# A change to a kernel

A Trainium2 kernel in Tile. Each change is traced through the code before it is run; then its result is given, and at the end why.

## The inputs

The reference program's inputs, by name, type and shape:

~~~text
x: float32 [2, 1024, 256]
ctx_1024: float32 [2, 77, 256]
mask_Bx1xSxS2_bk1: bool [2, 1, 1024, 77]
mask_Bx1xSxS2_ik1: int32 [2, 1, 1024, 77]
mask_BxSxS2_ik1: int32 [2, 1024, 77]
mask_BxS2_bf1: bool [2, 77]
L0_xattn_Wq: float32 [256, 256]
L0_xattn_bq: float32 [256]
L0_xattn_Wk: float32 [256, 256]
L0_xattn_bk: float32 [256]
L0_xattn_Wv: float32 [256, 256]
L0_xattn_bv: float32 [256]
L0_xattn_Wo: float32 [256, 256]
L0_xattn_bo: float32 [256]
L0_ffn_gate_w: float32 [8, 256]
L0_ffn_gate_b: float32 [8]
L0_ffn_expert_w: float32 [8, 256, 256]
L0_ffn_expert_b: float32 [8, 256]
L1_xattn_wq: float32 [256, 256]
L1_xattn_wk: float32 [256, 256]
L1_xattn_wv: float32 [256, 256]
L1_xattn_wo: float32 [256, 256]
L1_xattn_bo: float32 [256]
L1_ffn_rhs: float32 [256, 256]
L2_xattn_gamma: float32 [256]
L2_xattn_beta: float32 [256]
L2_ffn_gate_weight: float32 [8, 256]
L2_ffn_e_score_correction_bias: float32 [8]
L2_ffn_gate_proj: float32 [8, 128, 256]
L2_ffn_up_proj: float32 [8, 128, 256]
L2_ffn_down_proj: float32 [8, 256, 128]
L3_xattn_Wq: float32 [256, 1024]
L3_xattn_Wk: float32 [256, 256]
L3_xattn_Wv: float32 [256, 256]
L3_xattn_Wo: float32 [1024, 256]
L3_xattn_rel_pos_bias: float32 [16, 768]
L3_ffn_router_w: float32 [256, 8]
L3_ffn_router_b: float32 [8]
L3_ffn_w1: float32 [8, 256, 1024]
L3_ffn_b1: float32 [8, 1024]
L3_ffn_w2: float32 [8, 1024, 256]
L3_ffn_b2: float32 [8, 256]
L3_ffn_ow1: float32 [256, 1024]
L3_ffn_ob1: float32 [1024]
L3_ffn_ow2: float32 [1024, 256]
L3_ffn_ob2: float32 [256]
~~~

## The kernel

This version passes the check below. Parts that the changes do not touch are left out, as marked.

~~~python
from contextlib import ExitStack
import concourse.bass as bass
import concourse.tile as tile
from concourse import bass_isa, mybir
from concourse._compat import with_exitstack
F32 = mybir.dt.float32
BF16 = mybir.dt.bfloat16
U8 = mybir.dt.uint8
I32 = mybir.dt.int32
U32 = mybir.dt.uint32
AF = mybir.ActivationFunctionType
ALU = mybir.AluOpType
AX = mybir.AxisListType
PSUM = bass.MemoryType.PSUM
DRAM = bass.MemoryType.DRAM
P = 128
D = 256
KC = D // P
NB, S = 2, 1024
NT = NB * S
G, J = 4, 4
GT = P * J
L = 77
H = 16
HD = 16
E = 8
CAP = 320
HID = 1024
INTER = 128
RELW = S + L - 1
MAXREL = 768
EPS = 1e-5
MASKED = -1e30
MAGIC = 12582912.0
C_ID, C_TRI, C_BLK16, C_BLK64, C_EYE8, C_LT8, C_LT4, C_E320, C_TRASH, C_HEAD, C_END = (
    0, 128, 256, 264, 266, 330, 394, 410, 418, 434, 474
)
NCH = -(-8 * L // P)
@with_exitstack
def tile_layers(ctx: ExitStack, tc: tile.TileContext, a: dict, out: bass.AP):
    nc = tc.nc
    cp = ctx.enter_context(tc.tile_pool(name="const", bufs=1))
    xp = ctx.enter_context(tc.tile_pool(name="xs", bufs=1))
    wp = ctx.enter_context(tc.tile_pool(name="w", bufs=6))
    work = ctx.enter_context(tc.tile_pool(name="work", bufs=2))
    st = ctx.enter_context(tc.tile_pool(name="st", bufs=3))
    ps1 = ctx.enter_context(tc.tile_pool(name="ps1", bufs=1, space=PSUM))
    pst = ctx.enter_context(tc.tile_pool(name="pst", bufs=2, space=PSUM))
    psr = ctx.enter_context(tc.tile_pool(name="psr", bufs=1, space=PSUM))
    dp = ctx.enter_context(tc.tile_pool(name="dram", bufs=1, space=DRAM))
    ps2 = ctx.enter_context(tc.tile_pool(name="ps2", bufs=2, space=PSUM))
    def pbig(name):
        return ps2.tile([P, 2, 512], F32, tag="p2", name=name)
    turn = [0]
    def pone(name):
        turn[0] += 1
        pool, tag = ((ps1, "p1"), (pst, "pt"))[turn[0] % 2]
        return pool.tile([P, 512], F32, tag=tag, name=name)
    def pmid(name):
        return ps1.tile([P, 512], F32, tag="p1", name=name)
    def pside(name):
        return psr.tile([P, 512], F32, tag="pr", name=name)
    def pturn(name):
        return pst.tile([P, 512], F32, tag="pt", name=name)
    cst = cp.tile([P, C_END], F32, name="cst")
    nc.sync.dma_start(cst, a["consts"])
    ident = cst[:, C_ID : C_ID + P]
    xs = []
    for g in range(G):
        xg = xp.tile([P, J, D], F32, name=f"x{g}")
# ... lines 71 to 75 left out
    ctxT = cp.tile([P, KC, NB, L], F32, name="ctxT")
    nc.sync.dma_start(ctxT, a["ctxT"].rearrange("(c p) b k -> p c b k", p=P))
    ctxn = cp.tile([L, NB, D], F32, name="ctxn")
    nc.sync.dma_start(ctxn, a["ctxn"].rearrange("b k d -> k b d"))
    neghalf = cp.tile([P, J], F32, name="neghalf")
    nc.gpsimd.memset(neghalf, -0.5)
    identb = cp.tile([P, P], BF16, name="identb")
    nc.vector.tensor_copy(identb, ident)
    ones = cp.tile([P, P], F32, name="ones")
    nc.gpsimd.memset(ones, 1.0)
    def rowvec(name, n=D, parts=P):
        t = cp.tile([parts, n], F32, name=f"r_{name}")
        nc.sync.dma_start(t, a[name].partition_broadcast(parts))
        return t
    def weight(shape, name):
        return wp.tile(shape, F32, tag="w", name=name)
    def load_square(dst, name):
        nc.sync.dma_start(dst, a[name].rearrange("(c p) n -> p c n", p=P))
    def layernorm(x, out_tile, name, apply=nc.vector):
        stats = st.tile([P, J, 6], F32, tag="bns", name=f"bns_{name}")
        mv = st.tile([P, J, 2], F32, tag="mv", name=f"mv_{name}")
        rstd = st.tile([P, J], F32, tag="rstd", name=f"rstd_{name}")
        for j in range(J):
            nc.vector.bn_stats(stats[:, j, :], x[:, j, :])
            nc.vector.bn_aggr(mv[:, j, :], stats[:, j, :])
        nc.gpsimd.tensor_scalar(rstd, mv[:, :, 1], EPS, None, ALU.add)
        nc.gpsimd.tensor_tensor(rstd, rstd, neghalf, ALU.pow)
        for j in range(J):
            apply.tensor_scalar(
                out_tile[:, j, :], x[:, j, :], mv[:, j, 0:1], rstd[:, j : j + 1],
                ALU.subtract, ALU.mult,
            )
    def normed(g, name, transposed=True, apply=nc.vector):
        xn = work.tile([P, J, D], F32, tag="xn", name=f"xn_{name}")
        layernorm(xs[g], xn, name, apply)
        if not transposed:
            return xn, None
        xnT = work.tile([P, KC, GT], F32, tag="xnT", name=f"xnT_{name}")
        pt = pbig(f"pxnT_{name}")
        for c in range(KC):
            for j in range(J):
                nc.tensor.transpose(
                    pt[:, c, j * P : (j + 1) * P], xn[:, j, c * P : (c + 1) * P], ident
                )
            if c == 0:
                nc.scalar.copy(xnT[:, c, :], pt[:, c, :])
            else:
                nc.vector.tensor_copy(xnT[:, c, :], pt[:, c, :])
        return xn, xnT
    def small_logits(xnT, w, name):
        pl = pone(f"pl_{name}")[:, : J * E].rearrange("p (j e) -> p j e", e=E)
        for j in range(J):
            for kc in range(KC):
                nc.tensor.matmul(
                    pl[:, j, :], xnT[:, kc, j * P : (j + 1) * P], w[:, kc, :],
                    start=(kc == 0), stop=(kc == KC - 1),
                )
        return pl
    def top_mask(v, n, k, name):
        lt = cst[:, C_LT8 : C_LT8 + 64] if n == 8 else cst[:, C_LT4 : C_LT4 + 16]
        lt = lt.rearrange("p (e i) -> p e i", i=n).unsqueeze(1).to_broadcast([P, J, n, n])
        other = v.unsqueeze(2).to_broadcast([P, J, n, n])
        this = v.unsqueeze(3).to_broadcast([P, J, n, n])
        gt = st.tile([P, J, n, n], F32, tag="tm_gt", name=f"gt_{name}")
        eq = st.tile([P, J, n, n], F32, tag="tm_eq", name=f"eq_{name}")
        rank = st.tile([P, J, n], F32, tag="tm_rank", name=f"rank_{name}")
        for j in range(J):
            nc.vector.tensor_tensor(gt[:, j], other[:, j], this[:, j], ALU.is_gt)
            nc.vector.tensor_tensor(eq[:, j], other[:, j], this[:, j], ALU.is_equal)
            nc.vector.tensor_tensor(eq[:, j], eq[:, j], lt[:, j], ALU.mult)
        nc.vector.tensor_tensor(gt, gt, eq, ALU.add)
        nc.vector.tensor_reduce(rank, gt, AX.X, ALU.add)
        m = st.tile([P, J, n], F32, tag="tm_m", name=f"m_{name}")
        nc.vector.tensor_scalar(m, rank, float(k), None, ALU.is_lt)
        return m
    def bc(v, n):
        return v.unsqueeze(len(v.shape)).to_broadcast([*v.shape, n])
    def load_mask(pool, name):
        t = pool.tile([P, G, J * L], a[name].dtype, name=name)
        nc.sync.dma_start(t, a[name].rearrange("(g p j) k -> p g (j k)", p=P, j=J))
        return t
    def mask_bias(mb, mask, op, value=MASKED):
        for g in range(G):
            nc.vector.tensor_scalar(mb[:, g], mask[:, g], 0.0, value, op, ALU.mult)
        return mb.rearrange("p g (j k) -> p g j k", k=L)
    def pipelined(n, *stages):
        for step in range(n + len(stages) - 1):
            for k, stage in enumerate(stages):
                if 0 <= step - k < n:
                    stage(step - k)
    def softmax16(s, scale, name):
        mx = st.tile([P, H], F32, tag="mx", name=f"mx_{name}")
        nc.vector.tensor_reduce(mx, s, AX.X, ALU.max)
        nc.gpsimd.tensor_tensor(s, s, bc(mx, L), ALU.subtract)
        nc.scalar.activation(s, s, AF.Exp, scale=scale)
        sm = st.tile([P, H], F32, tag="sm", name=f"sm_{name}")
        nc.vector.tensor_reduce(sm, s, AX.X, ALU.add)
        nc.vector.reciprocal(sm, sm)
        nc.gpsimd.tensor_tensor(s, s, bc(sm, L), ALU.mult)
    def transposed4(s, pool, name, n):
        pt = pone(f"pPT_{name}")[:L, :]
        for i in range(4):
            nc.tensor.transpose(pt[:, i * P : (i + 1) * P], s[:, i, :], ident)
        t = pool.tile([L, 4, P], F32, tag="PT", name=f"PT_{name}")
        tf = t.rearrange("k i q -> k (i q)")
        if n % 2 == 0:
            nc.scalar.copy(tf, pt)
        else:
            nc.vector.tensor_copy(tf, pt)
        return t
    def wide(m):
        return min(P, 8 * L - m * P)
    def attention(lay, wnames, bo, mb, bq=None, bk=None, bv=None):
# ... lines 189 to 193 left out
        if bq is not None:
            bcol = cp.tile([P, 2, KC], F32, name=f"bcol_{lay}")
# ... lines 196 to 199 left out
        with tc.tile_pool(name=f"at_{lay}", bufs=2) as ap:
            kblk, vblk = [], []
            for b in range(NB):
# ... lines 203 to 209 left out
                kT = ap.tile([P, KC, L], F32, tag="kT", name=f"kT_{lay}{b}")
# ... lines 211 to 217 left out
                kb = ap.tile([P, KC, E, L], F32, tag="kblk", name=f"kblk_{lay}{b}")
# ... lines 219 to 229 left out
                v = ap.tile([L, D], F32, tag="v", name=f"v_{lay}{b}")
# ... lines 231 to 234 left out
                vd = dp.tile([H * L, HD], F32, name=f"vd_{lay}{b}")
# ... lines 236 to 238 left out
                vr = ap.tile([P, 2, NCH, HD], F32, tag="vr", name=f"vr_{lay}{b}")
# ... lines 240 to 248 left out
                vb = ap.tile([P, 2, NCH, 8, HD], F32, tag="vblk", name=f"vblk_{lay}{b}")
# ... lines 250 to 258 left out
            def tokens(g):
                xns[g] = normed(g, f"{lay}{g}", False, nc.vector)[0]
                nc.gpsimd.tensor_tensor(
                    xs[g], xs[g], bo_r.unsqueeze(1).to_broadcast([P, J, D]), ALU.add
                )
            def turned(g):
                xn = xns.pop(g)
                xnTs[g] = xnT = work.tile([P, KC, GT], F32, tag="xnT", name=f"xnT_{lay}{g}")
# ... lines 267 to 276 left out
            def queries(g):
                xnT = xnTs.pop(g)
                qT = ap.tile([P, KC, GT], F32, tag="qT", name=f"qT_{lay}{g}")
# ... lines 280 to 293 left out
            def scores(it):
                g, j = divmod(it, J)
                n = f"{lay}{g}{j}"
                s = ap.tile([P, 2, 8, L], F32, tag="s", name=f"s_{n}", bufs=5)
                for c in range(KC):
# ... lines 299 to 313 left out
                    for i in range(2):
                        sv = sc[:, i].rearrange("p (h k) -> p h k", k=L)
                        mx = st.tile([P, 4], F32, tag="mxc", name=f"mx_{n}{c}{i}", bufs=6)
# ... lines 317 to 322 left out
                    sm = st.tile([P, 8], F32, tag="smc", name=f"sm_{n}{c}", bufs=4)
# ... lines 324 to 327 left out
            def values(it):
# ... lines 329 to 334 left out
                for c in range(KC):
                    t = ap.tile([P, NCH, 2 * P], F32, tag="PT", name=f"PT_{n}{c}")
# ... lines 337 to 358 left out
                cT = ap.tile([P, KC, 2 * P], F32, tag="cT", name=f"cT_{n}")
# ... lines 360 to 371 left out
            def ahead(it):
                g, j = divmod(it, J)
                if g + 1 < G and j < 3:
                    (tokens, turned, queries)[j](g + 1)
            pipelined(G * J, ahead, scores, lambda it: None, lambda it: None, values)
    def layer0_attention():
        attention(
            "a0", ["L0_xattn_Wq", "L0_xattn_Wk", "L0_xattn_Wv", "L0_xattn_Wo"], "L0_xattn_bo",
            mask_bias(mb0, mask0, ALU.not_equal, -MASKED), "L0_xattn_bq", "L0_xattn_bk", "L0_xattn_bv",
        )
    def layer0_ffn():
# ... lines 383 to 392 left out
        gw = cp.tile([P, KC, E], F32, name="gw0")
        nc.sync.dma_start(gw, a["gate0T"].rearrange("(c p) e -> p c e", p=P))
        gb = rowvec("L0_ffn_gate_b", E)
        eb = cp.tile([E, D], F32, name="eb0")
        nc.sync.dma_start(eb, a["L0_ffn_expert_b"])
        for g in range(G):
# ... lines 399 to 401 left out
            lg = st.tile([P, J, E], F32, tag="lg", name=f"lg_{n}")
# ... lines 403 to 406 left out
            mx = st.tile([P, J], F32, tag="gmx", name=f"gmx_{n}")
# ... lines 408 to 413 left out
            gate = st.tile([P, J, E], F32, tag="gate", name=f"gate_{n}")
# ... lines 415 to 418 left out
            gT = st.tile([E, J, P], F32, tag="gT", name=f"gT_{n}", bufs=2)
# ... lines 420 to 439 left out
    def layer1_attention():
        attention(
            "a1", ["L1_xattn_wq", "L1_xattn_wk", "L1_xattn_wv", "L1_xattn_wo"], "L1_xattn_bo",
            mask_bias(mb1, mask1, ALU.is_equal, -MASKED),
        )
    def quantize(dst, src, rs, tmp, vector_scale):
        if vector_scale:
            nc.vector.tensor_tensor(tmp, src, rs, ALU.mult)
            nc.vector.tensor_scalar(tmp, tmp, 127.0, -127.0, ALU.min, ALU.max)
            nc.vector.tensor_scalar(tmp, tmp, MAGIC, None, ALU.add)
        else:
            nc.vector.tensor_scalar(tmp, src, rs, 127.0, ALU.mult, ALU.min)
            nc.vector.tensor_scalar(tmp, tmp, -127.0, MAGIC, ALU.max, ALU.add)
        nc.vector.tensor_scalar(dst, tmp, MAGIC, None, ALU.subtract)
    def layer1_ffn():
        with tc.tile_pool(name="q8", bufs=2) as qp:
            rw = weight([P, KC, D], "rhs")
            load_square(rw, "L1_ffn_rhs")
            am = qp.tile([P, KC, D], F32, name="rhs_am", bufs=1)
# ... lines 459 to 462 left out
            rsc = qp.tile([P, D], F32, name="rhs_scale", bufs=1)
            nc.vector.tensor_tensor(rsc, am[:, 0, :], am[:, 1, :], ALU.max)
            nc.vector.tensor_scalar(rsc, rsc, 1e-12, 1.0 / 127.0, ALU.max, ALU.mult)
            rrs = qp.tile([P, D], F32, name="rhs_rs", bufs=1)
            nc.vector.reciprocal(rrs, rsc)
            rq = qp.tile([P, KC, D], BF16, name="rhs_q", bufs=1)
# ... lines 469 to 471 left out
            for g in range(G):
                n = f"f1{g}"
                xn, _ = normed(g, n, transposed=False)
                lsc = st.tile([P, J], F32, tag="lsc", name=f"lsc_{n}")
                lrs = st.tile([P, J], F32, tag="lrs", name=f"lrs_{n}")
# ... lines 477 to 479 left out
                lq = qp.tile([P, J, D], BF16, tag="lq", name=f"lq_{n}")
                for j in range(J):
                    quantize(lq[:, j, :], xn[:, j, :], lrs[:, j : j + 1], xn[:, j, :], False)
                lqT = qp.tile([P, KC, J, P], BF16, tag="lqT", name=f"lqT_{n}")
                for c in range(KC):
                    pt = pst.tile([P, J, P], BF16, tag="pt", name=f"plq_{n}{c}")
# ... lines 486 to 488 left out
                for j in range(J):
# ... lines 490 to 496 left out
                    y = qp.tile([P, D], F32, tag="y8", name=f"y8_{n}{j}")
# ... lines 498 to 501 left out
    def layer2_attention():
        mb = mask_bias(mask2.bitcast(F32), mask2, ALU.is_equal)
        gamma, beta = rowvec("L2_xattn_gamma"), rowvec("L2_xattn_beta")
        with tc.tile_pool(name="a2", bufs=2) as ap:
            ss, sums = {}, {}
            def scores(g):
                n, b = f"a2{g}", g // 2
                _, xnT = normed(g, n)
                nc.gpsimd.tensor_tensor(
                    xs[g], xs[g], beta.unsqueeze(1).to_broadcast([P, J, D]), ALU.add
                )
                sc = pone(f"psc_{n}").rearrange("p (j k) -> p j k", j=J)[:, :, :L]
                for j in range(J):
                    for kc in range(KC):
                        nc.tensor.matmul(
                            sc[:, j, :], xnT[:, kc, j * P : (j + 1) * P], ctxT[:, kc, b, :],
                            start=(kc == 0), stop=(kc == KC - 1),
                        )
                s = ap.tile([P, J, L], F32, tag="s2", name=f"s_{n}")
                nc.vector.tensor_tensor(s, sc, mb[:, g], ALU.add)
                mx = st.tile([P, J], F32, tag="mx2", name=f"mx_{n}")
                nc.vector.tensor_reduce(mx, s, AX.X, ALU.max)
                nc.vector.tensor_tensor(s, s, bc(mx, L), ALU.subtract)
                nc.scalar.activation(s, s, AF.Exp, scale=1.0 / D**0.5)
                sm = st.tile([P, J], F32, tag="sm2", name=f"sm_{n}")
                nc.vector.tensor_reduce(sm, s, AX.X, ALU.add)
                nc.vector.reciprocal(sm, sm)
                ss[g], sums[g] = s, sm
            def values(g):
                n, b, sm = f"a2{g}", g // 2, sums.pop(g)
                pt = transposed4(ss.pop(g), ap, n, 0)
                o = ap.tile([P, J, D], F32, tag="o2", name=f"o_{n}")
                for j in range(J):
                    po = pone(f"po_{n}{j}")[:, :D]
                    nc.tensor.matmul(po, pt[:, j, :], ctxn[:, b, :], start=True, stop=True)
                    nc.scalar.activation(o[:, j, :], po, AF.Copy, scale=sm[:, j : j + 1])
                layernorm(o, o, f"{n}o")
                nc.gpsimd.tensor_tensor(
                    o, o, gamma.unsqueeze(1).to_broadcast([P, J, D]), ALU.mult
                )
                nc.gpsimd.tensor_tensor(xs[g], xs[g], o, ALU.add)
            pipelined(G, scores, values)
    def layer2_ffn():
# ... lines 545 to 551 left out
        gw = cp.tile([P, KC, E], F32, name="gw2")
        nc.sync.dma_start(gw, a["router2T"].rearrange("(c p) e -> p c e", p=P))
        gb = rowvec("L2_ffn_e_score_correction_bias", E)
        with tc.tile_pool(name="f2", bufs=2) as fp:
            for g in range(G):
# ... lines 557 to 559 left out
                sc = st.tile([P, J, E], F32, tag="sc", name=f"sc_{n}")
# ... lines 561 to 563 left out
                ch = st.tile([P, J, E], F32, tag="ch", name=f"ch_{n}")
# ... lines 565 to 568 left out
                gs = st.tile([P, J, 4], F32, tag="gs", name=f"gs_{n}")
# ... lines 570 to 573 left out
                cw = st.tile([P, J, E], F32, tag="cw", name=f"cw_{n}")
                nc.vector.tensor_tensor(cw, sc, keep, ALU.mult)
                tot = st.tile([P, J], F32, tag="tot", name=f"tot_{n}")
# ... lines 577 to 580 left out
                hT = fp.tile([P, E, GT], F32, tag="hT", name=f"hT_{n}")
                for e in range(E):
# ... lines 583 to 589 left out
                    sg = fp.tile([P, GT], F32, tag="sg", name=f"sg_{n}{e}")
# ... lines 591 to 609 left out
    KV = 4
    HD3 = 64
    def rope(dst_halves, ps, cos, sin, pool, parts, heads, name):
        t1 = pool.tile([parts, heads, HD3], F32, tag=f"r1_{heads}", name=f"r1_{name}")
        t2 = pool.tile([parts, heads, HD3], F32, tag=f"r2_{heads}", name=f"r2_{name}")
# ... lines 615 to 626 left out
    def layer3_attention():
# ... lines 628 to 634 left out
        with tc.tile_pool(name="a3", bufs=2) as ap, tc.tile_pool(name="a3c", bufs=1) as c3:
            cs = c3.tile([P, 2, 2, J, HD3], F32, name="cs")
# ... lines 637 to 642 left out
            csk = c3.tile([L, 2, HD3], F32, name="csk")
            nc.sync.dma_start(csk, a["ropek"].rearrange("i k d -> k i d"))
            m3 = c3.tile([P, NB, L], U8, name="m3")
            nc.sync.dma_start(m3, a["mask3"].partition_broadcast(P))
            mb3 = c3.tile([P, NB, L], F32, name="mb3")
            nc.vector.tensor_scalar(mb3, m3, 0.0, MASKED, ALU.is_equal, ALU.mult)
            kblk, vs = [], []
            for b in range(NB):
# ... lines 651 to 656 left out
                kd = c3.tile([L, KV, 2, HD3], F32, tag="kd", name=f"kd{b}")
# ... lines 658 to 667 left out
                kT = c3.tile([P, KV, L], F32, tag="kT3", name=f"kT3{b}")
                nc.scalar.copy(kT, pkT)
                kb = c3.tile([P, KV, 2, L], F32, name=f"kblk3{b}")
# ... lines 671 to 683 left out
                v = c3.tile([L, D], F32, name=f"v3{b}")
# ... lines 685 to 688 left out
            def queries(it):
# ... lines 690 to 693 left out
                rb = ap.tile([P, H, L], F32, tag="rb", name=f"rb_{n}")
# ... lines 695 to 709 left out
                q = ap.tile([P, H, HD3], F32, tag="q3", name=f"q_{n}")
# ... lines 711 to 715 left out
                qT = ap.tile([P, 8, P], F32, tag="qT3", name=f"qT_{n}")
# ... lines 717 to 725 left out
            def scores(it):
                g, j = divmod(it, J)
                n, qT, rb = f"a3{g}{j}", qTs.pop(it), rbs.pop(it)
                s = ap.tile([P, H, L], F32, tag="s3", name=f"s_{n}")
# ... lines 730 to 748 left out
            def values(it):
# ... lines 750 to 761 left out
                cT = ap.tile([P, 8, P], F32, tag="cT3", name=f"cT_{n}")
# ... lines 763 to 770 left out
            pipelined(G * J, queries, scores, values)
    NSLOT = E * CAP
    buf = dp.tile([NSLOT + NT, D], F32, name="buf")
    ybuf = dp.tile([NSLOT, D], F32, name="ybuf")
    def clear_slots():
        zero = cp.tile([P, D], F32, name="zero")
        nc.gpsimd.memset(zero, 0.0)
        nc.sync.dma_start(
            buf[:NSLOT, :].rearrange("(p r) d -> p r d", p=P),
            zero.unsqueeze(1).to_broadcast([P, NSLOT // P, D]),
        )
    def layer3_ffn():
        rw = cp.tile([P, KC, E], F32, name="rw3")
        nc.sync.dma_start(rw, a["L3_ffn_router_w"].rearrange("(c p) e -> p c e", p=P))
        rb = rowvec("L3_ffn_router_b", E)
        ow1 = weight([P, KC, HID], "ow1")
        load_square(ow1, "L3_ffn_ow1")
        ow2 = weight([P, HID // P, D], "ow2")
        load_square(ow2, "L3_ffn_ow2")
        NH = HID // P
        b1c = cp.tile([P, E + 1, NH], F32, name="b1c")
# ... lines 792 to 794 left out
        ob2 = rowvec("L3_ffn_ob2")
        tri = cst[:, C_TRI : C_TRI + P]
        e320 = cst[:, C_E320 : C_E320 + E]
        carry = cp.tile([P, E], F32, name="carry")
        nc.vector.memset(carry, 0.0)
        valid = cp.tile([P, G, J], F32, name="valid")
        islot = cp.tile([P, 2, G, J], U32, name="islot")
        def relu_bias(dst, src, b1, i):
            if i % 2 == 0:
                nc.scalar.activation(dst, src, AF.Relu, bias=b1)
            else:
                nc.vector.tensor_scalar(dst, src, b1, 0.0, ALU.add, ALU.max)
        with tc.tile_pool(name="f3", bufs=2) as fp:
            for g in range(G):
                n = f"f3{g}"
                xn, xnT = normed(g, n)
                pl = small_logits(xnT, rw, n)
                lg = st.tile([P, J, E], F32, tag="lg", name=f"lg_{n}")
                nc.vector.tensor_tensor(lg, pl, rb.unsqueeze(1).to_broadcast([P, J, E]), ALU.add)
                hot = top_mask(lg, E, 1, n)
                tot = st.tile([P, E], F32, tag="tot3", name=f"tot_{n}")
                nc.vector.tensor_reduce(
                    tot, hot.rearrange("p j e -> p e j"), AX.X, ALU.add
                )
                pr = pone(f"pr_{n}")[:, :E]
                nc.tensor.matmul(pr, tri, tot, start=True, stop=False)
                nc.tensor.matmul(pr, ones, carry, start=False, stop=True)
                nc.vector.tensor_tensor(carry, carry, tot, ALU.add)
                rank = st.tile([P, J, E], F32, tag="rank3", name=f"rank3_{n}")
                nc.vector.tensor_copy(rank[:, 0, :], pr)
                for j in range(1, J):
                    nc.vector.tensor_tensor(
                        rank[:, j, :], rank[:, j - 1, :], hot[:, j - 1, :], ALU.add
                    )
                nc.vector.tensor_tensor(rank, rank, hot, ALU.mult)
                r = st.tile([P, J], F32, tag="r3", name=f"r_{n}")
                nc.vector.tensor_reduce(r, rank, AX.X, ALU.add)
                nc.vector.tensor_tensor(
                    rank, hot, e320.unsqueeze(1).to_broadcast([P, J, E]), ALU.mult
                )
                first = st.tile([P, J], F32, tag="first3", name=f"first_{n}")
                nc.vector.tensor_reduce(first, rank, AX.X, ALU.add)
                v = valid[:, g, :]
                nc.vector.tensor_scalar(v, r, float(CAP), None, ALU.is_lt)
                nc.vector.tensor_tensor(r, r, v, ALU.mult)
                nc.vector.tensor_tensor(r, r, first, ALU.add)
                nc.vector.tensor_copy(islot[:, 0, g, :], r)
                trash = cst[:, C_TRASH + g * J : C_TRASH + (g + 1) * J]
                nc.vector.tensor_tensor(r, r, trash, ALU.subtract)
                nc.vector.tensor_tensor(r, r, v, ALU.mult)
                nc.vector.tensor_tensor(r, r, trash, ALU.add)
                nc.vector.tensor_copy(islot[:, 1, g, :], r)
                for j in range(J):
                    nc.gpsimd.indirect_dma_start(
                        out=buf,
                        out_offset=bass.IndirectOffsetOnAxis(
                            ap=islot[:, 1, g, j : j + 1], axis=0
                        ),
                        in_=xn[:, j, :], in_offset=None,
                    )
                inv = st.tile([P, J], F32, tag="inv3", name=f"inv_{n}")
                nc.vector.tensor_scalar(inv, v, -1.0, 1.0, ALU.mult, ALU.add)
                hT = fp.tile([P, NH, GT], F32, tag="hT3", name=f"hT_{n}")
                for h in range(NH):
                    ph = pone(f"ph_{n}{h}")
                    for kc in range(KC):
                        nc.tensor.matmul(
                            ph, ow1[:, kc, h * P : (h + 1) * P], xnT[:, kc, :],
                            start=(kc == 0), stop=(kc == KC - 1),
                        )
                    relu_bias(hT[:, h, :], ph, b1c[:, E, h : h + 1], h)
                for j in range(J):
                    x = xs[g][:, j, :]
                    po = pone(f"po_{n}{j}")[:, :D]
                    for h in range(NH):
                        nc.tensor.matmul(
                            po, hT[:, h, j * P : (j + 1) * P], ow2[:, h, :],
                            start=(h == 0), stop=(h == NH - 1),
                        )
                    y = fp.tile([P, D], F32, tag="yo3", name=f"yo_{n}{j}")
                    nc.vector.tensor_tensor(y, po, ob2, ALU.add)
                    nc.vector.scalar_tensor_tensor(
                        x, y, inv[:, j : j + 1], x, ALU.mult, ALU.add
                    )
            R = CAP // 80
            for e in range(E):
                w1 = weight([P, KC, HID], f"w1_{e}")
                nc.sync.dma_start(w1, a["L3_ffn_w1"][e].rearrange("(c p) n -> p c n", p=P))
                w2 = weight([P, NH, D], f"w2_{e}")
                nc.sync.dma_start(w2, a["L3_ffn_w2"][e].rearrange("(c p) n -> p c n", p=P))
                b2 = fp.tile([P, D], F32, tag="b2", name=f"b2_{e}")
                nc.sync.dma_start(b2, a["L3_ffn_b2"][e].partition_broadcast(P))
                xe = fp.tile([80, R, D], F32, tag="xe", name=f"xe_{e}")
                nc.sync.dma_start(
                    xe, buf[e * CAP : (e + 1) * CAP, :].rearrange("(r p) d -> p r d", p=80)
                )
                px = pbig(f"px_{e}")
                xT = fp.tile([P, KC, CAP], F32, tag="xT3", name=f"xT_{e}")
                for c in range(KC):
                    for r_ in range(R):
                        nc.tensor.transpose(
                            px[:, c, r_ * 80 : (r_ + 1) * 80], xe[:, r_, c * P : (c + 1) * P],
                            ident[:80, :80],
                        )
                nc.scalar.copy(xT[:, 0, :], px[:, 0, :CAP])
                nc.vector.tensor_copy(xT[:, 1, :], px[:, 1, :CAP])
                hT = fp.tile([P, NH, GT], F32, tag="hT3", name=f"hTe_{e}")
                for h in range(NH):
                    ph = pone(f"phe_{e}{h}")[:, :CAP]
                    for kc in range(KC):
                        nc.tensor.matmul(
                            ph, w1[:, kc, h * P : (h + 1) * P], xT[:, kc, :],
                            start=(kc == 0), stop=(kc == KC - 1),
                        )
                    relu_bias(hT[:, h, :CAP], ph, b1c[:, e, h : h + 1], h)
                ye = fp.tile([P, 3, D], F32, tag="ye", name=f"ye_{e}")
                for m in range(3):
                    rows = min(P, CAP - m * P)
                    po = pone(f"poe_{e}{m}")[:rows, :D]
                    for h in range(NH):
                        nc.tensor.matmul(
                            po, hT[:, h, m * P : m * P + rows], w2[:, h, :],
                            start=(h == 0), stop=(h == NH - 1),
                        )
                    nc.vector.tensor_tensor(ye[:rows, m, :], po, b2[:rows], ALU.add)
                y0 = e * CAP
                nc.sync.dma_start(
                    ybuf[y0 : y0 + 2 * P, :].rearrange("(m p) d -> p m d", p=P), ye[:, 0:2, :]
                )
                nc.sync.dma_start(ybuf[y0 + 2 * P : y0 + CAP, :], ye[: CAP - 2 * P, 2, :])
            for g in range(G):
                for j in range(J):
                    x = xs[g][:, j, :]
                    yt = fp.tile([P, D], F32, tag="yt", name=f"yt_{g}{j}", bufs=4)
                    nc.gpsimd.indirect_dma_start(
                        out=yt, out_offset=None, in_=ybuf,
                        in_offset=bass.IndirectOffsetOnAxis(
                            ap=islot[:, 0, g, j : j + 1], axis=0
                        ),
                    )
                    nc.vector.scalar_tensor_tensor(
                        x, yt, valid[:, g, j : j + 1], x, ALU.mult, ALU.add
                    )
    with tc.tile_pool(name="masks", bufs=1) as mp:
        mask0, mask1, mask2 = (load_mask(mp, f"mask{i}") for i in range(3))
        mb0 = mp.tile([P, G, J * L], BF16, name="mb0")
        mb1 = mp.tile([P, G, J * L], BF16, name="mb1")
# ... lines 942 to 948 left out
    layer3_attention()
    layer3_ffn()
    for g in range(G):
        nc.sync.dma_start(
            out[g * GT : (g + 1) * GT, :].rearrange("(p j) d -> p (j d)", j=J),
            xs[g].rearrange("p j d -> p (j d)"),
        )
def _constants(np):
    c = np.zeros((P, C_END), np.float32)
    p = np.arange(P)
    c[:, C_ID : C_ID + P] = np.eye(P)
    c[:, C_TRI : C_TRI + P] = p[:, None] < p[None, :]
    c[:, C_BLK16 : C_BLK16 + 8] = -(HD**-0.5) * (p[:, None] // 16 == np.arange(8))
    c[:, C_BLK64 : C_BLK64 + 2] = p[:, None] // 64 == np.arange(2)
    c[:, C_EYE8 : C_EYE8 + 64] = np.eye(8).reshape(-1)
    for at, n in ((C_LT8, 8), (C_LT4, 4)):
        i = np.arange(n)
        c[:, at : at + n * n] = (i[None, :] < i[:, None]).reshape(-1)
    c[:, C_E320 : C_E320 + E] = CAP * np.arange(E)
    token = GT * np.arange(G)[None, :, None] + J * p[:, None, None] + np.arange(J)[None, None, :]
    c[:, C_TRASH : C_TRASH + G * J] = E * CAP + token.reshape(P, G * J)
    head = (P * np.arange(NCH)[None, :] + p[:, None]) // L
    c[:, C_HEAD:C_END] = (head[:, :, None] == np.arange(8)).reshape(P, -1)
    return c
def _rope(np):
    inv = 1.0 / np.float32(10000.0) ** (np.arange(0, 64, 2, dtype=np.float32) / np.float32(64))
    f = np.repeat(np.outer(np.arange(S, dtype=np.float32), inv.astype(np.float32)), 2, axis=-1)
    sign = np.where(np.arange(64) < 32, -1.0, 1.0).astype(np.float32)
    return np.stack([np.cos(f), np.sin(f) * sign]).astype(np.float32)
# ... lines 978 to 1003 left out
def kernel(**inputs):
# ... lines 1005 to 1009 left out
    aps = {
        k[3:]: nc.dram_tensor(k, v.shape, mybir.dt.from_np(v.dtype), kind="ExternalInput").ap()
        for k, v in arrays.items()
    }
    out = nc.dram_tensor("out_x", (NT, D), F32, kind="ExternalOutput").ap()
# ... lines 1015 to 1019 left out
~~~

## The check

Each version is built for the chip and then run in the instruction-level simulator with its race detector on. The run must end, and the outputs must be finite and agree with the reference within bounds. A version can fail by a data race, a semaphore race, a deadlock, NaN or inf, wrong values, a read of memory that it has not written, or a refusal by the build. The simulator fills memory that was never written with NaN and refuses most reads of bytes that still belong to an earlier tile. Tile gives a tile its slot at its first write; tiles of one tag take their slots in the order in which the code first writes them, while other ready work may be reordered; a deadlock over slots is found when the kernel is built.

## Change 1, to the kernel above

~~~diff
--- before.py
+++ after.py
@@ -3,6 +3,7 @@
 import concourse.tile as tile
 from concourse import bass_isa, mybir
 from concourse._compat import with_exitstack
+from concourse.ap import dram_disjoint_views
 F32 = mybir.dt.float32
 BF16 = mybir.dt.bfloat16
 U8 = mybir.dt.uint8
@@ -32,7 +33,7 @@
 EPS = 1e-5
 MASKED = -1e30
 MAGIC = 12582912.0
-C_ID, C_TRI, C_BLK16, C_BLK64, C_EYE8, C_LT8, C_LT4, C_E320, C_TRASH, C_HEAD, C_END = (
+C_ID, C_TRI, C_BLK16, C_BLK64, C_EYE8, C_LT8, C_LT4, C_E320, C_TOKEN, C_HEAD, C_END = (
     0, 128, 256, 264, 266, 330, 394, 410, 418, 434, 474
 )
 NCH = -(-8 * L // P)
@@ -624,7 +625,7 @@
             )
         for dst in dst_halves:
             nc.gpsimd.tensor_tensor(dst, t1, t2, ALU.add)
-    def layer3_attention():
+    def layer3_attention(route):
         wq = weight([P, KC, H * HD3], "wq3")
         load_square(wq, "L3_xattn_Wq")
         wkv = weight([P, 2, KC, KV * HD3], "wkv3")
@@ -768,173 +769,217 @@
                         po, cT[:, c, :], wo[:, c, :], start=(c == 0), stop=(c == 7)
                     )
                 nc.vector.tensor_tensor(xs[g][:, j, :], xs[g][:, j, :], po, ALU.add)
-            pipelined(G * J, queries, scores, values)
+            def then(it):
+                if it % J == J - 1:
+                    route(it // J, ap)
+            pipelined(G * J, queries, scores, values, then)
     NSLOT = E * CAP
-    buf = dp.tile([NSLOT + NT, D], F32, name="buf")
-    ybuf = dp.tile([NSLOT, D], F32, name="ybuf")
+    ROW = 2 * D + 1
+    buf = dp.tile([NSLOT + NT, ROW], F32, name="buf")
+    NONE = 1e6
     def clear_slots():
-        zero = cp.tile([P, D], F32, name="zero")
-        nc.gpsimd.memset(zero, 0.0)
-        nc.sync.dma_start(
-            buf[:NSLOT, :].rearrange("(p r) d -> p r d", p=P),
-            zero.unsqueeze(1).to_broadcast([P, NSLOT // P, D]),
-        )
+        none = cp.tile([P, ROW], F32, name="none")
+        nc.gpsimd.memset(none[:, : 2 * D], 0.0)
+        nc.gpsimd.memset(none[:, 2 * D :], NONE)
+        n = (NSLOT + NT) // P
+        for i in range(2):
+            nc.sync.dma_start(
+                buf[i * n // 2 * P : (i + 1) * n // 2 * P, :].rearrange("(p r) d -> p r d", p=P),
+                none.unsqueeze(1).to_broadcast([P, n // 2, ROW]),
+            )
     def layer3_ffn():
         rw = cp.tile([P, KC, E], F32, name="rw3")
         nc.sync.dma_start(rw, a["L3_ffn_router_w"].rearrange("(c p) e -> p c e", p=P))
         rb = rowvec("L3_ffn_router_b", E)
-        ow1 = weight([P, KC, HID], "ow1")
-        load_square(ow1, "L3_ffn_ow1")
-        ow2 = weight([P, HID // P, D], "ow2")
-        load_square(ow2, "L3_ffn_ow2")
         NH = HID // P
         b1c = cp.tile([P, E + 1, NH], F32, name="b1c")
         with nc.allow_non_contiguous_dma(reason="hidden biases by partition"):
             nc.sync.dma_start(b1c[:, :E], a["L3_ffn_b1"].rearrange("e (h p) -> p e h", p=P))
             nc.sync.dma_start(b1c[:, E], a["L3_ffn_ob1"].rearrange("(h p) -> p h", p=P))
-        ob2 = rowvec("L3_ffn_ob2")
         tri = cst[:, C_TRI : C_TRI + P]
         e320 = cst[:, C_E320 : C_E320 + E]
         carry = cp.tile([P, E], F32, name="carry")
-        nc.vector.memset(carry, 0.0)
-        valid = cp.tile([P, G, J], F32, name="valid")
-        islot = cp.tile([P, 2, G, J], U32, name="islot")
+        over = cp.tile([P, 1], F32, name="over")
+        nc.gpsimd.memset(carry, 0.0)
+        nc.gpsimd.memset(over, 0.0)
+        views = iter(dram_disjoint_views(buf, G * J))
         def relu_bias(dst, src, b1, i):
             if i % 2 == 0:
                 nc.scalar.activation(dst, src, AF.Relu, bias=b1)
             else:
                 nc.vector.tensor_scalar(dst, src, b1, 0.0, ALU.add, ALU.max)
-        with tc.tile_pool(name="f3", bufs=2) as fp:
-            for g in range(G):
-                n = f"f3{g}"
-                xn, xnT = normed(g, n)
-                pl = small_logits(xnT, rw, n)
-                lg = st.tile([P, J, E], F32, tag="lg", name=f"lg_{n}")
-                nc.vector.tensor_tensor(lg, pl, rb.unsqueeze(1).to_broadcast([P, J, E]), ALU.add)
-                hot = top_mask(lg, E, 1, n)
-                tot = st.tile([P, E], F32, tag="tot3", name=f"tot_{n}")
-                nc.vector.tensor_reduce(
-                    tot, hot.rearrange("p j e -> p e j"), AX.X, ALU.add
-                )
-                pr = pone(f"pr_{n}")[:, :E]
-                nc.tensor.matmul(pr, tri, tot, start=True, stop=False)
-                nc.tensor.matmul(pr, ones, carry, start=False, stop=True)
-                nc.vector.tensor_tensor(carry, carry, tot, ALU.add)
-                rank = st.tile([P, J, E], F32, tag="rank3", name=f"rank3_{n}")
-                nc.vector.tensor_copy(rank[:, 0, :], pr)
-                for j in range(1, J):
-                    nc.vector.tensor_tensor(
-                        rank[:, j, :], rank[:, j - 1, :], hot[:, j - 1, :], ALU.add
-                    )
-                nc.vector.tensor_tensor(rank, rank, hot, ALU.mult)
-                r = st.tile([P, J], F32, tag="r3", name=f"r_{n}")
-                nc.vector.tensor_reduce(r, rank, AX.X, ALU.add)
+        def route(g, rp):
+            n = f"f3{g}"
+            row = rp.tile([P, J, ROW], F32, tag="row3", name=f"row_{n}")
+            layernorm(xs[g], row[:, :, :D], n)
+            nc.scalar.copy(row[:, :, D : 2 * D], xs[g])
+            nc.gpsimd.tensor_copy(
+                row[:, :, 2 * D], cst[:, C_TOKEN + g * J : C_TOKEN + (g + 1) * J]
+            )
+            xnT = work.tile([P, KC, GT], F32, tag="xnT", name=f"xnT_{n}")
+            for c in range(KC):
+                pt = pside(f"pxnT_{n}{c}")
+                for j in range(J):
+                    nc.tensor.transpose(
+                        pt[:, j * P : (j + 1) * P], row[:, j, c * P : (c + 1) * P], ident
+                    )
+                if c == 0:
+                    nc.scalar.copy(xnT[:, c, :], pt)
+                else:
+                    nc.vector.tensor_copy(xnT[:, c, :], pt)
+            pl = small_logits(xnT, rw, n)
+            lg = st.tile([P, J, E], F32, tag="lg", name=f"lg_{n}")
+            nc.vector.tensor_tensor(lg, pl, rb.unsqueeze(1).to_broadcast([P, J, E]), ALU.add)
+            hot = top_mask(lg, E, 1, n)
+            tot = st.tile([P, E], F32, tag="tot3", name=f"tot_{n}")
+            nc.vector.tensor_reduce(tot, hot.rearrange("p j e -> p e j"), AX.X, ALU.add)
+            pr = pside(f"pr_{n}")[:, :E]
+            nc.tensor.matmul(pr, tri, tot, start=True, stop=False)
+            nc.tensor.matmul(pr, ones, carry, start=False, stop=True)
+            nc.vector.tensor_tensor(carry, carry, tot, ALU.add)
+            rank = st.tile([P, J, E], F32, tag="rank3", name=f"rank3_{n}")
+            nc.vector.tensor_copy(rank[:, 0, :], pr)
+            for j in range(1, J):
                 nc.vector.tensor_tensor(
-                    rank, hot, e320.unsqueeze(1).to_broadcast([P, J, E]), ALU.mult
-                )
-                first = st.tile([P, J], F32, tag="first3", name=f"first_{n}")
-                nc.vector.tensor_reduce(first, rank, AX.X, ALU.add)
-                v = valid[:, g, :]
-                nc.vector.tensor_scalar(v, r, float(CAP), None, ALU.is_lt)
-                nc.vector.tensor_tensor(r, r, v, ALU.mult)
-                nc.vector.tensor_tensor(r, r, first, ALU.add)
-                nc.vector.tensor_copy(islot[:, 0, g, :], r)
-                trash = cst[:, C_TRASH + g * J : C_TRASH + (g + 1) * J]
-                nc.vector.tensor_tensor(r, r, trash, ALU.subtract)
-                nc.vector.tensor_tensor(r, r, v, ALU.mult)
-                nc.vector.tensor_tensor(r, r, trash, ALU.add)
-                nc.vector.tensor_copy(islot[:, 1, g, :], r)
-                for j in range(J):
-                    nc.gpsimd.indirect_dma_start(
-                        out=buf,
-                        out_offset=bass.IndirectOffsetOnAxis(
-                            ap=islot[:, 1, g, j : j + 1], axis=0
-                        ),
-                        in_=xn[:, j, :], in_offset=None,
-                    )
-                inv = st.tile([P, J], F32, tag="inv3", name=f"inv_{n}")
-                nc.vector.tensor_scalar(inv, v, -1.0, 1.0, ALU.mult, ALU.add)
+                    rank[:, j, :], rank[:, j - 1, :], hot[:, j - 1, :], ALU.add
+                )
+            nc.vector.tensor_tensor(rank, rank, hot, ALU.mult)
+            r = st.tile([P, J], F32, tag="r3", name=f"r_{n}")
+            nc.vector.tensor_reduce(r, rank, AX.X, ALU.add)
+            nc.vector.tensor_tensor(
+                rank, hot, e320.unsqueeze(1).to_broadcast([P, J, E]), ALU.mult
+            )
+            first = st.tile([P, J], F32, tag="first3", name=f"first_{n}")
+            nc.vector.tensor_reduce(first, rank, AX.X, ALU.add)
+            o = st.tile([P, J], F32, tag="o3", name=f"o_{n}")
+            nc.vector.tensor_scalar(o, r, float(CAP), None, ALU.is_ge)
+            ot = st.tile([P, 1], F32, tag="ot3", name=f"ot_{n}")
+            nc.vector.tensor_reduce(ot, o, AX.X, ALU.add)
+            nc.vector.tensor_tensor(r, r, first, ALU.add)
+            po = pside(f"pov_{n}")[:, :1]
+            nc.tensor.matmul(po, tri, ot, start=True, stop=False)
+            nc.tensor.matmul(po, ones, over, start=False, stop=True)
+            nc.vector.tensor_tensor(over, over, ot, ALU.add)
+            os = st.tile([P, J], F32, tag="os3", name=f"os_{n}")
+            nc.vector.tensor_scalar(os[:, 0:1], po, float(NSLOT), None, ALU.add)
+            for j in range(1, J):
+                nc.vector.tensor_tensor(
+                    os[:, j : j + 1], os[:, j - 1 : j], o[:, j - 1 : j], ALU.add
+                )
+            nc.vector.tensor_tensor(os, os, r, ALU.subtract)
+            nc.vector.tensor_tensor(os, os, o, ALU.mult)
+            to = st.tile([P, J], U32, tag="to3", name=f"to_{n}")
+            nc.vector.tensor_tensor(to, os, r, ALU.add)
+            for j in range(J):
+                nc.gpsimd.indirect_dma_start(
+                    out=next(views),
+                    out_offset=bass.IndirectOffsetOnAxis(ap=to[:, j : j + 1], axis=0),
+                    in_=row[:, j, :], in_offset=None,
+                )
+        def experts():
+            outs = iter(dram_disjoint_views(out, E * 3 + 16))
+            def load(n, fp, row0, rows, b2):
+                m = -(-rows // P)
+                xe = fp.tile([P, 4, ROW], F32, tag="xe", name=f"xe_{n}")
+                full = rows // P
+                nc.sync.dma_start(
+                    xe[:, :full], buf[row0 : row0 + full * P, :].rearrange("(m p) d -> p m d", p=P)
+                )
+                if full < m:
+                    nc.sync.dma_start(xe[: rows - full * P, full], buf[row0 + full * P : row0 + rows, :])
+                bt = fp.tile([P, D], F32, tag="b2", name=f"b2_{n}")
+                nc.sync.dma_start(bt, b2.partition_broadcast(P))
+                parts = [(i, min(P, rows - i * P)) for i in range(m)]
+                xT = fp.tile([P, KC, GT], F32, tag="xT3", name=f"xT_{n}")
+                for c in range(KC):
+                    px = pone(f"px_{n}{c}")
+                    for i, w in parts:
+                        nc.tensor.transpose(
+                            px[:, i * P : i * P + w], xe[:w, i, c * P : (c + 1) * P],
+                            ident[:w, :w],
+                        )
+                    if c == 0:
+                        nc.scalar.copy(xT[:, c, :rows], px[:, :rows])
+                    else:
+                        nc.vector.tensor_copy(xT[:, c, :rows], px[:, :rows])
+                to = fp.tile([P, 4], U32, tag="ids", name=f"ids_{n}")
+                for lo, hi, w in ((0, full, P), (full, m, rows - full * P)):
+                    if lo < hi:
+                        nc.vector.tensor_copy(to[:w, lo:hi], xe[:w, lo:hi, 2 * D])
+                        nc.gpsimd.tensor_tensor(
+                            xe[:w, lo:hi, D : 2 * D], xe[:w, lo:hi, D : 2 * D],
+                            bt[:w].unsqueeze(1).to_broadcast([w, hi - lo, D]), ALU.add,
+                        )
+                return xe, xT, to, parts, rows
+            def hidden(n, fp, xT, rows, w1, b1):
                 hT = fp.tile([P, NH, GT], F32, tag="hT3", name=f"hT_{n}")
                 for h in range(NH):
-                    ph = pone(f"ph_{n}{h}")
+                    ph = pbig(f"ph_{n}{h // 2}") if h % 2 == 0 else ph
                     for kc in range(KC):
                         nc.tensor.matmul(
-                            ph, ow1[:, kc, h * P : (h + 1) * P], xnT[:, kc, :],
+                            ph[:, h % 2, :rows], w1[:, kc, h * P : (h + 1) * P], xT[:, kc, :rows],
                             start=(kc == 0), stop=(kc == KC - 1),
                         )
-                    relu_bias(hT[:, h, :], ph, b1c[:, E, h : h + 1], h)
-                for j in range(J):
-                    x = xs[g][:, j, :]
-                    po = pone(f"po_{n}{j}")[:, :D]
+                    relu_bias(hT[:, h, :rows], ph[:, h % 2, :rows], b1c[:, b1, h : h + 1], h)
+                return hT
+            def answer(n, fp, hT, w2, xe, to, parts):
+                ye = fp.tile([P, 4, D], F32, tag="ye", name=f"ye_{n}")
+                for i, w in parts:
+                    po = pone(f"poe_{n}{i}")[:w, :D]
                     for h in range(NH):
                         nc.tensor.matmul(
-                            po, hT[:, h, j * P : (j + 1) * P], ow2[:, h, :],
+                            po, hT[:, h, i * P : i * P + w], w2[:, h, :],
                             start=(h == 0), stop=(h == NH - 1),
                         )
-                    y = fp.tile([P, D], F32, tag="yo3", name=f"yo_{n}{j}")
-                    nc.vector.tensor_tensor(y, po, ob2, ALU.add)
-                    nc.vector.scalar_tensor_tensor(
-                        x, y, inv[:, j : j + 1], x, ALU.mult, ALU.add
-                    )
-            R = CAP // 80
-            for e in range(E):
-                w1 = weight([P, KC, HID], f"w1_{e}")
-                nc.sync.dma_start(w1, a["L3_ffn_w1"][e].rearrange("(c p) n -> p c n", p=P))
-                w2 = weight([P, NH, D], f"w2_{e}")
-                nc.sync.dma_start(w2, a["L3_ffn_w2"][e].rearrange("(c p) n -> p c n", p=P))
-                b2 = fp.tile([P, D], F32, tag="b2", name=f"b2_{e}")
-                nc.sync.dma_start(b2, a["L3_ffn_b2"][e].partition_broadcast(P))
-                xe = fp.tile([80, R, D], F32, tag="xe", name=f"xe_{e}")
-                nc.sync.dma_start(
-                    xe, buf[e * CAP : (e + 1) * CAP, :].rearrange("(r p) d -> p r d", p=80)
-                )
-                px = pbig(f"px_{e}")
-                xT = fp.tile([P, KC, CAP], F32, tag="xT3", name=f"xT_{e}")
-                for c in range(KC):
-                    for r_ in range(R):
-                        nc.tensor.transpose(
-                            px[:, c, r_ * 80 : (r_ + 1) * 80], xe[:, r_, c * P : (c + 1) * P],
-                            ident[:80, :80],
-                        )
-                nc.scalar.copy(xT[:, 0, :], px[:, 0, :CAP])
-                nc.vector.tensor_copy(xT[:, 1, :], px[:, 1, :CAP])
-                hT = fp.tile([P, NH, GT], F32, tag="hT3", name=f"hTe_{e}")
-                for h in range(NH):
-                    ph = pone(f"phe_{e}{h}")[:, :CAP]
-                    for kc in range(KC):
-                        nc.tensor.matmul(
-                            ph, w1[:, kc, h * P : (h + 1) * P], xT[:, kc, :],
-                            start=(kc == 0), stop=(kc == KC - 1),
-                        )
-                    relu_bias(hT[:, h, :CAP], ph, b1c[:, e, h : h + 1], h)
-                ye = fp.tile([P, 3, D], F32, tag="ye", name=f"ye_{e}")
-                for m in range(3):
-                    rows = min(P, CAP - m * P)
-                    po = pone(f"poe_{e}{m}")[:rows, :D]
-                    for h in range(NH):
-                        nc.tensor.matmul(
-                            po, hT[:, h, m * P : m * P + rows], w2[:, h, :],
-                            start=(h == 0), stop=(h == NH - 1),
-                        )
-                    nc.vector.tensor_tensor(ye[:rows, m, :], po, b2[:rows], ALU.add)
-                y0 = e * CAP
-                nc.sync.dma_start(
-                    ybuf[y0 : y0 + 2 * P, :].rearrange("(m p) d -> p m d", p=P), ye[:, 0:2, :]
-                )
-                nc.sync.dma_start(ybuf[y0 + 2 * P : y0 + CAP, :], ye[: CAP - 2 * P, 2, :])
-            for g in range(G):
-                for j in range(J):
-                    x = xs[g][:, j, :]
-                    yt = fp.tile([P, D], F32, tag="yt", name=f"yt_{g}{j}", bufs=4)
+                    nc.vector.tensor_tensor(ye[:w, i, :], po, xe[:w, i, D : 2 * D], ALU.add)
                     nc.gpsimd.indirect_dma_start(
-                        out=yt, out_offset=None, in_=ybuf,
-                        in_offset=bass.IndirectOffsetOnAxis(
-                            ap=islot[:, 0, g, j : j + 1], axis=0
-                        ),
-                    )
-                    nc.vector.scalar_tensor_tensor(
-                        x, yt, valid[:, g, j : j + 1], x, ALU.mult, ALU.add
-                    )
+                        out=next(outs),
+                        out_offset=bass.IndirectOffsetOnAxis(ap=to[:w, i : i + 1], axis=0),
+                        in_=ye[:w, i, :], in_offset=None, bounds_check=NT - 1, oob_is_err=False,
+                    )
+            with tc.tile_pool(name="f3", bufs=2) as fp:
+                ow1 = weight([P, KC, HID], "ow1")
+                load_square(ow1, "L3_ffn_ow1")
+                ow2 = weight([P, NH, D], "ow2")
+                load_square(ow2, "L3_ffn_ow2")
+                made = {}
+                def first(k):
+                    if k == 0:
+                        made[k] = (ow1, ow2), load("o0", fp, NSLOT, GT, a["L3_ffn_ob2"])
+                        return
+                    e = k - 1
+                    w1 = weight([P, KC, HID], f"w1_{e}")
+                    nc.sync.dma_start(w1, a["L3_ffn_w1"][e].rearrange("(c p) n -> p c n", p=P))
+                    w2 = weight([P, NH, D], f"w2_{e}")
+                    nc.sync.dma_start(w2, a["L3_ffn_w2"][e].rearrange("(c p) n -> p c n", p=P))
+                    made[k] = (w1, w2), load(f"e{e}", fp, e * CAP, CAP, a["L3_ffn_b2"][e])
+                def second(k):
+                    w, (xe, xT, to, parts, rows) = made[k]
+                    hT = hidden(f"e{k}", fp, xT, rows, w[0], (k - 1) % (E + 1))
+                    made[k] = w[1], hT, xe, to, parts
+                def third(k):
+                    w2, hT, xe, to, parts = made.pop(k)
+                    answer(f"e{k}", fp, hT, w2, xe, to, parts)
+                for step in range(E + 3):
+                    for stage, k in ((third, step - 2), (second, step - 1), (first, step)):
+                        if 0 <= k <= E:
+                            stage(k)
+                pc = pone("pover")[:, :1]
+                nc.tensor.matmul(pc, ones, over, start=True, stop=True)
+                cnt = cp.tile([1, 1], I32, name="cnt")
+                nc.vector.tensor_copy(cnt, pc[:1])
+                more = nc.values_load(
+                    cnt[0:1, 0:1], min_val=0, max_val=NT,
+                    skip_runtime_bounds_check_because="a count of tokens",
+                )
+                with tc.If(more > GT):
+                    for i in range(1, 4):
+                        xe, xT, to, parts, rows = load(
+                            f"o{i}", fp, NSLOT + i * GT, GT, a["L3_ffn_ob2"]
+                        )
+                        hT = hidden(f"o{i}", fp, xT, rows, ow1, E)
+                        answer(f"o{i}", fp, hT, ow2, xe, to, parts)
+        return route, experts
     with tc.tile_pool(name="masks", bufs=1) as mp:
         mask0, mask1, mask2 = (load_mask(mp, f"mask{i}") for i in range(3))
         mb0 = mp.tile([P, G, J * L], BF16, name="mb0")
@@ -946,13 +991,9 @@
         layer2_attention()
     clear_slots()
     layer2_ffn()
-    layer3_attention()
-    layer3_ffn()
-    for g in range(G):
-        nc.sync.dma_start(
-            out[g * GT : (g + 1) * GT, :].rearrange("(p j) d -> p (j d)", j=J),
-            xs[g].rearrange("p j d -> p (j d)"),
-        )
+    route, experts = layer3_ffn()
+    layer3_attention(route)
+    experts()
 def _constants(np):
     c = np.zeros((P, C_END), np.float32)
     p = np.arange(P)
@@ -966,7 +1007,7 @@
         c[:, at : at + n * n] = (i[None, :] < i[:, None]).reshape(-1)
     c[:, C_E320 : C_E320 + E] = CAP * np.arange(E)
     token = GT * np.arange(G)[None, :, None] + J * p[:, None, None] + np.arange(J)[None, None, :]
-    c[:, C_TRASH : C_TRASH + G * J] = E * CAP + token.reshape(P, G * J)
+    c[:, C_TOKEN : C_TOKEN + G * J] = token.reshape(P, G * J)
     head = (P * np.arange(NCH)[None, :] + p[:, None]) // L
     c[:, C_HEAD:C_END] = (head[:, :, None] == np.arange(8)).reshape(P, -1)
     return c
~~~

### Trace

1. Hunks in the diff's order.
 - Import of `dram_disjoint_views`; `C_TRASH` becomes `C_TOKEN`, same columns 418..434.
 - `layer3_attention(route)` gains a fourth stage `then`, which calls `route(it // J, ap)`.
 - `buf` widens to [4608, 513]; `ybuf` goes. `clear_slots` writes all 4608 rows in two DMAs from `none`.
 - `layer3_ffn` is split into set-up, `route` (new tag `row3` in pool `a3`; PSUM tags `pr`, `p1`, `pt`) and `experts` (pool `f3`; tags `xe`, `b2`, `xT3`, `ids`, `hT3`, `ye`; weight tag `w`; PSUM `p2`, `p1`, `pt`), with a `tc.If`.
 - `out` is now written by scatters, and the final store loop goes.
 - The call order becomes `layer3_ffn()`, `layer3_attention(route)`, `experts()`; `_constants` fills bare token numbers.

2. Clear. n = 4608 / 128 = 36. For i = 0, `i * n // 2 * P` is 0 and the end is 18·128 = 2304. For i = 1 the range is 2304..4608. Each half views as [128, 18, 513], the shape of the broadcast source. `none` is set in columns 0..511 to 0.0 and in column 512 to 1e6. Every row of `buf` is therefore written before any scatter, the overflow area included.

3. Row contents. `layernorm(xs[g], row[:, :, :D], n)` fills 0..255, `nc.scalar.copy` fills 256..511, and the gpsimd copy fills column 512 from `C_TOKEN + g * J`, 4 columns into [P, 4]. All 513 floats exist before the scatter. All operands of the Pool copy are in SBUF, which suits the rule that GpSimd cannot touch PSUM.

4. Is `xs[g]` final when `route(g)` runs? `then` is stage 3, so at step s it takes s-3. Group 0 is routed at it = 3, step 6; `values(3)` ran at step 5. Its last write is the printed add into `xs[g][:, j, :]`. The last route is it = 15, step 18, and `values(15)` was at step 17. Program order gives the dependency, and Tile tracks it. Final.

5. Routing arithmetic. `r` is the rank within the expert and `o` is 1 where r >= 320. `po` is the count of overflow in earlier partitions plus all earlier groups (`ones` times `over`). `os[:, 0]` adds 2560, and for j = 1..3 it adds the previous `o`. Then (os - r)·o + r selects the overflow row or the expert slot. `r` already includes `first` at that point and is used consistently. The order within a group is partition, then j, so all rows are distinct; the maximum is 2560 + 2047 = 4607, inside `buf`. All values are exact in fp32 and land in U32 `to`.

6. Accumulation in `pr` and `po`: each is a two-matmul chain in its own `pside` tile, with `start=True` first. Tag `pr` has one slot; in route the order is pxnT c=0, its copy, pxnT c=1, its copy, `pr`, `tensor_copy`, `pov`, `tensor_scalar`. Each tile is read before the next is written and none needs a later one. No circular wait appears here. The PSUM pools stay at 1 + 2 + 1 + 4 = 8 banks.

7. Do the views suffice? 4 groups × 4 j = 16 `next(views)` against `G * J` = 16. For `outs`: o0 has 4 parts, experts 8 × 3 = 24, the `If` 3 × 4 = 12; the sum is 40 = `E * 3 + 16`. Neither iterator runs dry.

8. Order of scatters among themselves. The Trainium skill says nothing orders DMAs across the engines, so disjointness must hold in fact. For `buf` step 5 shows distinct rows. For `out`, each token number stands in exactly one row; unfilled rows carry 1e6, which `bounds_check=NT - 1, oob_is_err=False` drops. The duplicate 1e6 indices thus write nothing. The loads read plain `buf`, and the views come from that same tile after `clear_slots()`. That the helper still ties views to their parent is builder behaviour not printed, and it stays a residual risk.

9. Loads. Expert: rows = 320, full = 2, m = 3; the second DMA fills `xe[:64, 2]`. Transposes use widths 128, 128, 64, so xT columns 0..319 are written. `ids` gets columns 0..1 on 128 partitions and column 2 on 64. Overflow: rows = 512, full = m = 4, and the second tuple has lo = hi and is skipped. `answer` reads `xe[:w, i, D : 2 * D]` and `to[:w, i]`, exactly the written parts. No stale byte is read.

10. Stage keys. `second(0)` uses b1 = -1 % 9 = 8 = E, the overflow bias column; `second(1)` uses 0; `second(8)` uses 7. Weights are paired in `made`. In `hidden`, `ph` is made at even h and reused at odd h, and its two halves are separate banks. Each chain has its own start, so no bank's bits are cleared mid-group.

11. Slots in `experts`. At step s the order is third(s-2), second(s-1), first(s). `xe` of s-2 is finished before `xe` of s is written, so two slots do. `hT3` of s-1 comes after third(s-2). `ids`, `ye` and `xT3` close the same way.

12. Weights: `ow1` and `ow2` stay live until the `If` and pin two of six slots. Can the rest turn in four? When first(s) writes, live are w2 of s-1 and the two new ones; w1 of s-1 was last read in second(s-1) and w2 of s-2 in third(s-2). That is three of four. Slots come from a free pool, so a pinned slot is not the one the seventh tile must wait for. No deadlock. In the `If`, o3 needs o1's `xe`, freed inside the same block.

13. `xnT` in `work`, two slots: `route` takes one and uses it up within the call. The use in `queries` is left out; if one is held per group, the order g+1, route g, g+2 still leaves one free.

14. Space during `a3`. `row3` is 4·513·4 = 8208 B, twice 16416. The printed `a3` tiles with `rope` at 16 heads in that pool come to about 77.1 KB; `c3` about 17.7 KB; `w` 49152, `xs` 16384, `work` 16384, `st` about 15.9 KB, const about 15 KB. The sum is about 207.6 KB against about 212,800 B. Some row vectors and the rope pool are left out, so the total cannot be fixed; what is printed fits narrowly. `f3` is about 67.7 KB and comes after `a3` is released.

15. `pc`: ones times `over` gives the total overflow, copied to I32 `cnt` on one partition. If it is at most 512, o0 handles everything; otherwise 512..2047 are covered by o1..o3. Every token row of `out` is written. The value is x + b2 + FFN, and the old `inv` path gives the same for overflow.

16. Weighing. No fault follows from the printed lines. The riskiest access is the set of unordered scatters into `buf` and `out`; it closes on the distinct `to` values and `bounds_check=NT - 1, oob_is_err=False`. Remaining doubts are SBUF space in `a3` and the helper's dependency tracking. The forecast is a pass.

Verdict before the run: it passes the check (chance of passing: 71 in 100).

### Result

The version passed the check. It also gave the right result on a Trainium2 chip.

## Why change 1 passed

A near version deadlocked:

~~~text
DeadlockException: Deadlock detected!
Tile xe_e1_7599 (needed by I-7600, InstDMACopy from kernel.py::885) is waiting for a slot of tag 'xe' of pool 'f3' (bufs=2); all of that tag's slots are held by xe_e0_7545, xe_o0_7521.
Tile b2_e3_7803 (needed by I-7804, InstDMACopy from kernel.py::891) is waiting for a slot of tag 'b2' of pool 'f3' (bufs=2); all of that tag's slots are held by b2_e1_7602, b2_e2_7709.
Tile w2_2_7704 (needed by I-7705, InstDMACopy from kernel.py::954) is waiting for a slot of tag 'w' of pool 'w' (bufs=6); all of that tag's slots are held by ow1_7517, ow2_7519, w1_1_7595, w1_2_7702, w2_0_7543, w2_1_7597.
[cut]
~~~

From that version to this one:

~~~diff
--- before.py
+++ after.py
@@ -961,5 +961,8 @@
                     w2, hT, xe, to, parts = made.pop(k)
                     answer(f"e{k}", fp, hT, w2, xe, to, parts)
-                pipelined(E + 1, first, second, third)
+                for step in range(E + 3):
+                    for stage, k in ((third, step - 2), (second, step - 1), (first, step)):
+                        if 0 <= k <= E:
+                            stage(k)
                 pc = pone("pover")[:, :1]
                 nc.tensor.matmul(pc, ones, over, start=True, stop=True)
~~~

The place that could most easily have broken is the turnover of `xe`, which has two slots. Its last reader is the add in `answer`, `nc.vector.tensor_tensor(ye[:w, i, :], po, xe[:w, i, D : 2 * D], ALU.add)`, so item k holds its slot until `third(k)`. The line that keeps it right is `for stage, k in ((third, step - 2), (second, step - 1), (first, step)):`. At step 2 it writes `third(0)`, the last use of `xe_o0`, before `first(2)` asks for `xe_e1`.

The near version's `pipelined(E + 1, first, second, third)` wrote `first(2)` before `third(0)`. The message shows the result: `xe_e1` waits while `xe_e0` and `xe_o0` hold both slots.

Ready work may move ahead, so code order on `xe` alone need not deadlock. The message does not print the return edge. Likely it is PSUM: the two `px` tiles of e1 come from `pone` and take tags `p1` and `pt` before the `poe` tiles of o0, and tiles of one tag are first written in code order. `px` waits for `xe_e1`, `poe` for `px`, and the slot for `answer`.

The weight line agrees: six slots are held, `w2_0` among them, whose reader is `third(1)`. In the new order five of six are live. The tag-order rule comes from the check's text.

The trace in hindsight. The forecast was right. Step 11 decided it, with step 12: stage order frees `xe` before the next write, and weights take three of the four slots that `ow1` and `ow2` leave. Neither step followed the shared `pone` tags, the likely return edge of the near version's cycle, and step 16 ranked the scatters as riskier.

Step 5 is false in "the maximum is 2560 + 2047 = 4607": the first 320 tokens of an expert do not overflow, so at most 2048 - 320 = 1728 do, and the last row is 4287. The bound inside `buf` still holds.

Steps 13 and 14 rested on left-out lines, and step 8 on unseen builder behaviour. The build settles the space doubt, and the race-checked run found no race through the views.

To carry over. When a software pipeline over two-slot tags is introduced, check whether the stage that last reads an old tile is written before the stage that allocates its successor, and whether both stages draw from one PSUM tag, whose first writes keep code order.
